# Rescheduling the tail of the attention phase: last output projections, early MLP weight sums and the second MLP unit

A Trainium2 kernel in Tile, reviewed for correctness before it was run.

## The reference

~~~python
import numpy as np
import jax
import jax.numpy as jnp
def _softmax(x, axis=-1):
    return jax.nn.softmax(x, axis=axis)
def _gelu(x):
    return jax.nn.gelu(x, approximate=True)
def _silu(x):
    return jax.nn.silu(x)
def _sigmoid(x):
    return jax.nn.sigmoid(x)
def _layernorm(x, axis=-1, eps=1e-05):
    m = jnp.mean(x, axis=axis, keepdims=True)
    v = jnp.var(x, axis=axis, keepdims=True)
    return (x - m) / jnp.sqrt(v + eps)
def _scatter_add(tgt, idx, src, axis=0):
    return tgt.at[idx].add(src)
def _segment_sum(src, seg, n):
    return jax.ops.segment_sum(src, seg, n)
kernel_name = 'mk_cond_seq_d2_seqx_r2_d6ee20'
def setup_inputs(seed: int=0):
    np.random.seed(seed)
    _w = jnp.asarray
    def _rec_inputs():
        import jax
        import jax.numpy as jnp
        _rk = jax.random.key(seed)
        x = 1.648e-05 + 1 * jax.random.normal(jax.random.fold_in(_rk, 1), (4, 1024, 512), jnp.float32)
        _lenS = 1024 - jax.random.randint(jax.random.fold_in(_rk, 7), (4,), 0, max(1, 1024 // 4) + 1, jnp.int32)
        _lenS2 = 1024 - jax.random.randint(jax.random.fold_in(_rk, 8), (4,), 0, max(1, 1024 // 4) + 1, jnp.int32)
        cond_1024 = 0.00191187 + 0.999416 * jax.random.normal(jax.random.fold_in(_rk, 11), (4, 512), jnp.float32)
        _validS = jnp.arange(1024)[None, :] < _lenS[:, None]
        _validS2 = jnp.arange(1024)[None, :] < _lenS2[:, None]
        _causal = jnp.tril(jnp.ones((1024, 1024), dtype=bool))
        mask_BxSxSx11_ik0 = jnp.where(jnp.ones((4, 1024, 1024, 11), dtype=bool), 0, 1).astype(jnp.int32)
        return (x, cond_1024, mask_BxSxSx11_ik0)
    x, cond_1024, mask_BxSxSx11_ik0 = _rec_inputs()
    def _L0_cond_setup():
        import jax, jax.numpy as jnp
        import numpy as np
        NONGT = 20
        H = 16
        NEG = -9000000000000000.0
        def _gat_attention(self_feat, cond_adj, label_bias, Wq, bq, Wk, bk, Wout, bout):
            B, N, F = self_feat.shape
            ng = min(NONGT, N)
            dh = F // H
            kv = self_feat[:, :ng]
            qh = (self_feat @ Wq.T + bq).reshape(B, N, H, dh)
            kh = (kv @ Wk.T + bk).reshape(B, ng, H, dh)
            aff = jnp.einsum('bnhd,bmhd->bnhm', qh, kh) * (1.0 / np.sqrt(dh))
            mask = cond_adj[:, :, None, :] > 0
            aff = jnp.where(mask, aff, NEG) + label_bias[:, :, None, :]
            w = jax.nn.softmax(aff, axis=-1)
            out_t = jnp.einsum('bnhm,bmf->bnhf', w, kv)
            out = jnp.einsum('bnhf,hgf->bnhg', out_t, Wout) + bout.reshape(H, F // H)
            return out.reshape(B, N, F)
        def _forward(v, q, adj, W_self, b_self, w_bias, b_bias, Wq, bq, Wk, bk, Wout, bout):
            adj_f = adj.astype(jnp.float32)
            exp_v = v
            row_zero = exp_v.sum(-1) == 0
            q_exp = jnp.where(row_zero[..., None], 0.0, q[:, None, :])
            vcq = jnp.concatenate([exp_v, q_exp], axis=-1)
            self_feat = vcq @ W_self.T + b_self
            output = self_feat
            for d in range(2):
                A = adj_f if d == 0 else jnp.swapaxes(adj_f, 1, 2)
                A = A[:, :, :NONGT, :]
                cond = A.sum(-1)
                vb = A @ w_bias + b_bias
                output = output + _gat_attention(self_feat, cond, vb, Wq[d], bq[d], Wk[d], bk[d], Wout[d], bout[d])
            rel = jax.nn.relu(output)
            return exp_v + rel
        key = jax.random.key(seed)
        ks = jax.random.split(key, 8)
        B, N, L, F, Q = (128, 36, 11, 512, 512)
        IN = F + Q
        s = 0.02
        return {'v': jax.random.normal(ks[0], (B, N, F), jnp.float32), 'q': jax.random.normal(ks[1], (B, Q), jnp.float32), 'adj': jax.random.randint(ks[2], (B, N, N, L), 0, 2, jnp.int32), 'W_self': jax.random.normal(ks[3], (F, IN), jnp.float32) * s, 'b_self': jnp.zeros((F,), jnp.float32), 'w_bias': jax.random.normal(ks[4], (L,), jnp.float32) * s, 'b_bias': jnp.zeros((), jnp.float32), 'Wq': jax.random.normal(ks[5], (2, F, F), jnp.float32) * s, 'bq': jnp.zeros((2, F), jnp.float32), 'Wk': jax.random.normal(ks[6], (2, F, F), jnp.float32) * s, 'bk': jnp.zeros((2, F), jnp.float32), 'Wout': jax.random.normal(ks[7], (2, H, F // H, F), jnp.float32) * s, 'bout': jnp.zeros((2, F), jnp.float32)}
    _L0_cond_all = _L0_cond_setup()
    _L0_cond_in = {k: v for k, v in _L0_cond_all.items() if k in ('W_self', 'b_self', 'w_bias', 'b_bias', 'Wq', 'bq', 'Wk', 'bk', 'Wout', 'bout')}
    del _L0_cond_all
    def _L1_cond_setup():
        import jax, jax.numpy as jnp
        import numpy as np
        B, T, DIM = (4, 512, 512)
        COND = 512
        HEADS, DH = (16, 64)
        INNER = HEADS * DH
        MLP = 2048
        EPS = 1e-05
        def _layernorm(x):
            mu = jnp.mean(x, axis=-1, keepdims=True)
            var = jnp.mean(jnp.square(x - mu), axis=-1, keepdims=True)
            return (x - mu) * jax.lax.rsqrt(var + EPS)
        def _modulate(x, shift, scale):
            return x * (1.0 + scale) + shift
        def _attention(x, W_qkv, W_out, b_out):
            Bq, Tq, _ = x.shape
            qkv = x @ W_qkv
            q, k, v = jnp.split(qkv, 3, axis=-1)
            q = q.reshape(Bq, Tq, HEADS, DH)
            k = k.reshape(Bq, Tq, HEADS, DH)
            v = v.reshape(Bq, Tq, HEADS, DH)
            scale = DH ** (-0.5)
            attn = jnp.einsum('bqhd,bkhd->bhqk', q, k) * scale
            attn = jax.nn.softmax(attn, axis=-1)
            out = jnp.einsum('bhqk,bkhd->bqhd', attn, v).reshape(Bq, Tq, INNER)
            return out @ W_out + b_out
        def _ff(x, W1, b1, W2, b2):
            return jax.nn.gelu(x @ W1 + b1, approximate=False) @ W2 + b2
        key = jax.random.key(seed)
        ks = jax.random.split(key, 12)
        s = 0.02
        return {'x': jax.random.normal(ks[0], (B, T, DIM), jnp.float32), 'c': jax.random.normal(ks[1], (B, 1, COND), jnp.float32), 'W_mod': jax.random.normal(ks[2], (COND, 6 * DIM), jnp.float32) * s, 'b_mod': jax.random.normal(ks[3], (6 * DIM,), jnp.float32) * s, 'W_qkv': jax.random.normal(ks[4], (DIM, 3 * INNER), jnp.float32) * s, 'W_out': jax.random.normal(ks[5], (INNER, DIM), jnp.float32) * s, 'b_out': jax.random.normal(ks[6], (DIM,), jnp.float32) * s, 'W1': jax.random.normal(ks[7], (DIM, MLP), jnp.float32) * s, 'b1': jax.random.normal(ks[8], (MLP,), jnp.float32) * s, 'W2': jax.random.normal(ks[9], (MLP, DIM), jnp.float32) * s, 'b2': jax.random.normal(ks[10], (DIM,), jnp.float32) * s}
    _L1_cond_all = _L1_cond_setup()
    _L1_cond_in = {k: v for k, v in _L1_cond_all.items() if k in ('W_mod', 'b_mod', 'W_qkv', 'W_out', 'b_out', 'W1', 'b1', 'W2', 'b2')}
    del _L1_cond_all
    return {'x': x, 'cond_1024': cond_1024, 'mask_BxSxSx11_ik0': mask_BxSxSx11_ik0, 'L0_cond_W_self': _L0_cond_in['W_self'], 'L0_cond_b_self': _L0_cond_in['b_self'], 'L0_cond_w_bias': _L0_cond_in['w_bias'], 'L0_cond_b_bias': _L0_cond_in['b_bias'], 'L0_cond_Wq': _L0_cond_in['Wq'], 'L0_cond_bq': _L0_cond_in['bq'], 'L0_cond_Wk': _L0_cond_in['Wk'], 'L0_cond_bk': _L0_cond_in['bk'], 'L0_cond_Wout': _L0_cond_in['Wout'], 'L0_cond_bout': _L0_cond_in['bout'], 'L1_cond_W_mod': _L1_cond_in['W_mod'], 'L1_cond_b_mod': _L1_cond_in['b_mod'], 'L1_cond_W_qkv': _L1_cond_in['W_qkv'], 'L1_cond_W_out': _L1_cond_in['W_out'], 'L1_cond_b_out': _L1_cond_in['b_out'], 'L1_cond_W1': _L1_cond_in['W1'], 'L1_cond_b1': _L1_cond_in['b1'], 'L1_cond_W2': _L1_cond_in['W2'], 'L1_cond_b2': _L1_cond_in['b2']}
def reference(x, cond_1024, mask_BxSxSx11_ik0, L0_cond_W_self, L0_cond_b_self, L0_cond_w_bias, L0_cond_b_bias, L0_cond_Wq, L0_cond_bq, L0_cond_Wk, L0_cond_bk, L0_cond_Wout, L0_cond_bout, L1_cond_W_mod, L1_cond_b_mod, L1_cond_W_qkv, L1_cond_W_out, L1_cond_b_out, L1_cond_W1, L1_cond_b1, L1_cond_W2, L1_cond_b2):
    import jax
    import jax.numpy as jnp
    def _L0_cond_ref(v, q, adj, W_self, b_self, w_bias, b_bias, Wq, bq, Wk, bk, Wout, bout):
        import jax, jax.numpy as jnp
        import numpy as np
        NONGT = 20
        H = 16
        NEG = -9000000000000000.0
        def _gat_attention(self_feat, cond_adj, label_bias, Wq, bq, Wk, bk, Wout, bout):
            B, N, F = self_feat.shape
            ng = min(NONGT, N)
            dh = F // H
            kv = self_feat[:, :ng]
            qh = (self_feat @ Wq.T + bq).reshape(B, N, H, dh)
            kh = (kv @ Wk.T + bk).reshape(B, ng, H, dh)
            aff = jnp.einsum('bnhd,bmhd->bnhm', qh, kh) * (1.0 / np.sqrt(dh))
            mask = cond_adj[:, :, None, :] > 0
            aff = jnp.where(mask, aff, NEG) + label_bias[:, :, None, :]
            w = jax.nn.softmax(aff, axis=-1)
            out_t = jnp.einsum('bnhm,bmf->bnhf', w, kv)
            out = jnp.einsum('bnhf,hgf->bnhg', out_t, Wout) + bout.reshape(H, F // H)
            return out.reshape(B, N, F)
        def _forward(v, q, adj, W_self, b_self, w_bias, b_bias, Wq, bq, Wk, bk, Wout, bout):
            adj_f = adj.astype(jnp.float32)
            exp_v = v
            row_zero = exp_v.sum(-1) == 0
            q_exp = jnp.where(row_zero[..., None], 0.0, q[:, None, :])
            vcq = jnp.concatenate([exp_v, q_exp], axis=-1)
            self_feat = vcq @ W_self.T + b_self
            output = self_feat
            for d in range(2):
                A = adj_f if d == 0 else jnp.swapaxes(adj_f, 1, 2)
                A = A[:, :, :NONGT, :]
                cond = A.sum(-1)
                vb = A @ w_bias + b_bias
                output = output + _gat_attention(self_feat, cond, vb, Wq[d], bq[d], Wk[d], bk[d], Wout[d], bout[d])
            rel = jax.nn.relu(output)
            return exp_v + rel
        return _forward(v, q, adj, W_self, b_self, w_bias, b_bias, Wq, bq, Wk, bk, Wout, bout)
    def _L1_cond_ref(x, c, W_mod, b_mod, W_qkv, W_out, b_out, W1, b1, W2, b2):
        import jax, jax.numpy as jnp
        import numpy as np
        B, T, DIM = (4, 512, 512)
        COND = 512
        HEADS, DH = (16, 64)
        INNER = HEADS * DH
        MLP = 2048
        EPS = 1e-05
        def _layernorm(x):
            mu = jnp.mean(x, axis=-1, keepdims=True)
            var = jnp.mean(jnp.square(x - mu), axis=-1, keepdims=True)
            return (x - mu) * jax.lax.rsqrt(var + EPS)
        def _modulate(x, shift, scale):
            return x * (1.0 + scale) + shift
        def _attention(x, W_qkv, W_out, b_out):
            Bq, Tq, _ = x.shape
            qkv = x @ W_qkv
            q, k, v = jnp.split(qkv, 3, axis=-1)
            q = q.reshape(Bq, Tq, HEADS, DH)
            k = k.reshape(Bq, Tq, HEADS, DH)
            v = v.reshape(Bq, Tq, HEADS, DH)
            scale = DH ** (-0.5)
            attn = jnp.einsum('bqhd,bkhd->bhqk', q, k) * scale
            attn = jax.nn.softmax(attn, axis=-1)
            out = jnp.einsum('bhqk,bkhd->bqhd', attn, v).reshape(Bq, Tq, INNER)
            return out @ W_out + b_out
        def _ff(x, W1, b1, W2, b2):
            return jax.nn.gelu(x @ W1 + b1, approximate=False) @ W2 + b2
        mod = jax.nn.silu(c) @ W_mod + b_mod
        sh_msa, sc_msa, g_msa, sh_mlp, sc_mlp, g_mlp = jnp.split(mod, 6, axis=-1)
        x = x + g_msa * _attention(_modulate(_layernorm(x), sh_msa, sc_msa), W_qkv, W_out, b_out)
        x = x + g_mlp * _ff(_modulate(_layernorm(x), sh_mlp, sc_mlp), W1, b1, W2, b2)
        return x
    x = _L0_cond_ref(x, cond_1024, mask_BxSxSx11_ik0, L0_cond_W_self, L0_cond_b_self, L0_cond_w_bias, L0_cond_b_bias, L0_cond_Wq, L0_cond_bq, L0_cond_Wk, L0_cond_bk, L0_cond_Wout, L0_cond_bout)
    x = _L1_cond_ref(x, cond_1024[:, None, :], L1_cond_W_mod, L1_cond_b_mod, L1_cond_W_qkv, L1_cond_W_out, L1_cond_b_out, L1_cond_W1, L1_cond_b1, L1_cond_W2, L1_cond_b2)
    return x
_drawn_inputs = setup_inputs
def setup_inputs(seed=0):
    import zlib
    import numpy as np
    out = dict(_drawn_inputs(seed))
    spreads = {'L0_cond_b_self': (0.0, 0.1),
     'L0_cond_bq': (0.0, 0.1),
     'L0_cond_bk': (0.0, 0.1),
     'L0_cond_bout': (0.0, 0.1)}
    factors = {'L1_cond_b_mod': 8.0, 'L1_cond_b_out': 8.0, 'L1_cond_b1': 8.0, 'L1_cond_b2': 8.0}
    for name, (base, spread) in spreads.items():
        noise = np.random.default_rng([zlib.crc32(name.encode()), seed]).standard_normal(out[name].shape)
        drawn = base * np.exp(spread * noise) if base else spread * noise
        out[name] = jnp.asarray(drawn.astype(out[name].dtype))
    for name, factor in factors.items():
        out[name] = (out[name] * factor).astype(out[name].dtype)
    return out
~~~

## The kernel before

This version passed the check below.

Parts that the change does not touch are left out, as marked.

~~~python
from contextlib import ExitStack
import numpy as np
import concourse.bacc as bacc
import concourse.bass as bass
import concourse.tile as tile
from concourse import mybir
from concourse._compat import with_exitstack
from concourse.bass_utils import run_bass_kernel_spmd
from concourse.masks import make_identity
F32 = mybir.dt.float32
I32 = mybir.dt.int32
AF = mybir.ActivationFunctionType
ALU = mybir.AluOpType
AX = mybir.AxisListType
PSUM = bass.MemoryType.PSUM
P = 128
S = 1024
F = 512
FC = F // P
NT = S // P
GH, GD, NG, NL = 16, 32, 20, 11
GHC = P // GD
GCH = GH // GHC
NEG = 9000000000000000.0
H, D = 16, 64
INNER = H * D
MLP = 2048
MC = MLP // P
NGRP = 4
EPS = 1e-05
# ... lines 31 to 57 left out
):
    nc = tc.nc
    B = cond.shape[0]
    NTA = B * NT
    KV = B * NG
# ... lines 63 to 69 left out
    cst = ctx.enter_context(tc.tile_pool(name="cst", bufs=1))
    ident = cst.tile([P, P], F32, name="ident")
    make_identity(nc, ident)
    eps = cst.tile([P, 1], F32, name="eps")
# ... lines 74 to 76 left out
    N_VEC = FC + 2 * FC + 2 * FC + MC + 6 * FC
    V_SELF, V_K, V_Q, V_1, V_MOD = 0, FC, 3 * FC, 5 * FC, 5 * FC + MC
    vecs = cst.tile([P, N_VEC], F32, name="vecs")
    modT = cst.tile([P, 4 * FC, B], F32, name="modT")
    SH_A, SC_A, SH_M, SC_M = 0, FC, 2 * FC, 3 * FC
    gates = cst.tile([P, F], F32, name="gates")
    mv1 = cst.tile([P, NTA, 2], F32, name="mv1")
    mv2 = cst.tile([P, NTA, 2], F32, name="mv2")
    rs1 = cst.tile([P, NTA], F32, name="rs1")
    rs2 = cst.tile([P, NTA], F32, name="rs2")
    nm1 = cst.tile([P, NTA], F32, name="nm1")
    nm2 = cst.tile([P, NTA], F32, name="nm2")
    def statistics(xt, mv, pool):
        st = pool.tile([P, 6], F32, name="st", tag="st", bufs=2)
# ... lines 91 to 101 left out
    with ExitStack() as gctx:
        KC0 = GH * 2 * NG // P
        HF = GH * NG
        gp = gctx.enter_context(tc.tile_pool(name="gp", bufs=1))
        kp = gp.tile([P, B, FC, 2 * HF], F32, name="kp")
        qbB = gp.tile([P, B, 2 * HF], F32, name="qbB")
        vb = gp.tile([P, B, KC0, P], F32, name="vb")
        qrB = gp.tile([P, B, F], F32, name="qrB")
        bsB = gp.tile([P, F], F32, name="bsB")
        wx = gp.tile([P, FC, F], F32, name="wx")
        scT = gp.tile([P, FC, 32], F32, name="scT")
        wb = gp.tile([P, NL], F32, name="wb")
        bb = gp.tile([P, 1], F32, name="bb")
        bmB = gp.tile([P, F], F32, name="bmB")
        boB = gp.tile([P, F], F32, name="boB")
        with ExitStack() as sctx:
            sp = sctx.enter_context(tc.tile_pool(name="sp", bufs=1))
            sps = sctx.enter_context(tc.tile_pool(name="sps", bufs=4, space=PSUM))
            mps = sctx.enter_context(tc.tile_pool(name="mps", bufs=2, space=PSUM))
            vcq = sp.tile([KV, 2 * F], F32, name="vcq")
            cnd = sp.tile([B, F], F32, name="cnd")
# ... lines 123 to 127 left out
            wq_in = sp.tile([P, FC, F], F32, name="wq_in")
            for t, src in ((wx, w_selfT[:F]), (wq_in, w_selfT[F:])):
                nc.sync.dma_start(t, src.rearrange("(c p) f -> p c f", p=P))
            rows = sp.tile([N_VEC, P], F32, name="rows")
# ... lines 132 to 140 left out
            for d in range(2):
                for src in (gwkT, gwq, gwoT):
                    t = sp.tile([P, FC, F], F32, name=f"w{d}", tag=f"w{len(ws)}")
                    nc.sync.dma_start(t, src[d].rearrange("(c p) f -> p c f", p=P))
                    ws.append(t)
            gboB = sp.tile([KV, 2, F], F32, name="gboB")
# ... lines 147 to 151 left out
            pv = sps.tile([P, F], F32, name="pv", tag="s")
            nc.tensor.transpose(pv[:, :N_VEC], rows, ident[:N_VEC, :N_VEC])
            nc.vector.tensor_copy(vecs, pv[:, :N_VEC])
            silu = sp.tile([B, F], F32, name="silu")
            nc.scalar.activation(silu, cnd, AF.Silu)
            condT = sp.tile([P, FC, B], F32, name="condT")
            nc.vector.memset(scT, 0.0)
            for t, src in ((condT, cnd), (scT[:, :, :B], silu)):
                pc = sps.tile([P, FC, B], F32, name="pc", tag="s")
# ... lines 161 to 163 left out
            pq = sps.tile([P, F], F32, name="pq", tag="s")
# ... lines 165 to 168 left out
            qrows = sp.tile([B, F], F32, name="qrows")
            nc.vector.tensor_copy(qrows, pq[:B])
            for b in range(B):
                pr = sps.tile([P, F], F32, name="pr", tag="s")
                nc.tensor.matmul(pr, lhsT=one_hot(0, b), rhs=qrows, start=True, stop=True)
                evac(b, qrB[:, b, :], pr)
            nz = sp.tile([KV, 1], F32, name="nz")
# ... lines 176 to 178 left out
            vcqT = sp.tile([P, 2 * FC, KV], F32, name="vcqT")
            for h in range(2):
                pt = sps.tile([P, FC, P], F32, name="pt", tag="s")
# ... lines 182 to 185 left out
            sfT = sp.tile([P, FC, KV], F32, name="sfT")
            for c in range(FC):
                pf = sps.tile([P, F], F32, name="pf", tag="s")
# ... lines 189 to 200 left out
            spr = sp.tile([KV, B, 2, GH, 2, NG], F32, name="spr")
# ... lines 202 to 208 left out
            own = sp.tile([P, KC0, GHC, GD], F32, name="own")
            nc.gpsimd.memset(own, 1.0)
            W2 = 2 * NG
            skip = P - (GHC - 1) * W2
            for at, sign in ((0, 1), (W2 - 1, -1)):
                nc.gpsimd.affine_select(
                    out=own,
                    in_=own,
# ... lines 217 to 223 left out
            for d in range(2):
                wk, wq, wo = ws[3 * d : 3 * d + 3]
                pk = sps.tile([P, GCH, KV], F32, name="pk", tag="s")
# ... lines 227 to 235 left out
                po = sps.tile([P, F], F32, name="pvr", tag="s")
# ... lines 237 to 240 left out
                v = sp.tile([KV, F], F32, name="vrow", tag="vrow", bufs=2)
                nc.vector.tensor_tensor(v, po[:KV], gboB[:, d, :], ALU.add)
                vrow.append(v)
                kh = sp.tile([P, GCH, KV], F32, name="kh", tag="kh", bufs=2)
# ... lines 245 to 250 left out
                kbd = sp.tile([P, GCH, B, GHC, NG], F32, name="kbd", tag="kbd", bufs=2)
                nc.gpsimd.memset(kbd, 0.0)
                for h in range(GHC):
                    q = slice(GD * h, GD * (h + 1))
# ... lines 255 to 259 left out
                for c in range(GCH):
                    flat = kbd[:, c].rearrange("p b h m -> p (b h m)")
                    for f in range(FC):
                        pw = sps.tile([P, B, GHC, NG], F32, name="pw", tag="s")
# ... lines 264 to 271 left out
                    pb = sps.tile([P, B, GHC, NG], F32, name="pb", tag="s")
# ... lines 273 to 280 left out
            for b in range(B):
                pv2 = mps.tile([P, KC0, P], F32, name="pv2", tag="m")
# ... lines 283 to 292 left out
        rp = ctx.enter_context(tc.tile_pool(name="rp", bufs=1, side="right", reuse_waits="tile"))
        qp = ctx.enter_context(tc.tile_pool(name="qp", bufs=1, side="right", reuse_waits="tile"))
        VB = 4
        xl, hT, wqk, wv, qT, kT, w1g, part = {}, {}, {}, {}, {}, {}, {}, {}
        NORM = ((x1d, mv1, rs1, nm1, SH_A, SC_A), (x2d, mv2, rs2, nm2, SH_M, SC_M))
        def norm_load(st, k):
            for i in range(k * VB, (k + 1) * VB):
                t = rp.tile([P, F], F32, name="xl", tag="xl", bufs=VB)
# ... lines 301 to 315 left out
        def norm_T(st, k, c, bank, on_act=True):
            sh, sc = NORM[st][4:]
            b = k * VB // NT
            if st == 1 and k > 0:
                hT[st, k] = hT[st, 0]
            elif c == 0:
                hT[st, k] = rp.tile([P, FC, VB * P], F32, name="hT", tag="hT", bufs=2)
# ... lines 323 to 328 left out
            if on_act:
                nc.scalar.activation(hT[st, k][:, c, :], pt, AF.Identity, scale=scale, bias=shift)
            else:
                nc.vector.tensor_scalar(hT[st, k][:, c, :], pt, scale, shift, ALU.mult, ALU.add)
        def load_w(held, key, tag, src, cols):
            t = rp.tile([P, FC, 2, P], F32, name=tag, tag=tag, bufs=1 if tag == "wv" else 2)
# ... lines 335 to 344 left out
        def mm_qk(b, gp, k, n, half, bank):
            held = (qT, kT)[k]
            if (b, gp) not in held:
                held[b, gp] = qp.tile([P, S], F32, name="qk"[k] + "T", tag="qk"[k] + "T", bufs=2)
            if half == 0:
                part["qk", k, n] = bank("pqk")
            pt = part["qk", k, n]
            for c in (2 * half, 2 * half + 1):
                nc.tensor.matmul(
# ... lines 354 to 359 left out
            if half == 1:
                if k == 0:
                    nc.scalar.mul(qT[b, gp][:, n * F : (n + 1) * F], pt, float(D**-0.5))
                else:
                    o = kT[b, gp].rearrange("p (c m k) -> p m k c", c=4, m=NT)
                    nc.scalar.copy(o[:, n * 4 : n * 4 + 4], pt.rearrange("p (m k c) -> p m k c", c=4, k=32))
        HB = F // 2
# ... lines 367 to 376 left out
        def seven(get, short, lhs, rhs, nk, room, done, nq=2, view=lambda t: t):
# ... lines 378 to 396 left out
            def last():
                s6 = room() if room else s5[0]
                nc.vector.tensor_tensor(s6, view(b), view(s5[0]), ALU.add)
                done(1, 1, s6)
# ... lines 401 to 416 left out
        def with_two(**kw):
# ... lines 418 to 425 left out
            ]
        ex, tx = {}, {}
        PIECE = {0: (0, 0), 1: (0, 1), 3: (1, 1), 6: (1, 0)}
        SUM_A, SUM_B = {4: 0, 5: 1, 2: 2}, {4: 0, 5: 1, 3: 2}
        def weight_sums(e, key, w, home):
            ex[key] = home()
            o = [ex[key][:, k * HB : (k + 1) * HB].rearrange("p (c f) -> p c f", c=2) for k in range(3)]
            sums_a(e, o, w[:, :2, 0, :], w[:, 2:, 0, :], w[:, :2, 1, :], w[:, 2:, 1, :])
        def of_weights(key, w, which, c):
            if which in SUM_A:
                at = SUM_A[which] * HB + c * P
                return ex[key][:, at : at + P]
            h, f = PIECE[which]
            return w[:, 2 * f + c, h, :]
        def row_sums(b):
            tx[b] = xp.tile([P, 6, F], F32, name="tx", tag="tx")
# ... lines 442 to 444 left out
            def one():
                nc.vector.tensor_tensor(o[0], b12, b11, ALU.subtract)
                nc.vector.tensor_tensor(o[1], b22, o[0], ALU.subtract)
            def two(k, e=nc.gpsimd):
                if k == 0:
                    e.tensor_tensor(b12, b22, b12, ALU.subtract)
                else:
                    e.tensor_tensor(o[2], b21, o[1], ALU.subtract)
            return one, two
# ... lines 454 to 459 left out
        def mlp_rows():
            h = hT[1, 0]
            if "mlp" not in tx:
                tx["mlp"] = xp.tile([P, 6, F], F32, name="tx", tag="tx")
            o = [tx["mlp"][:, k, :].rearrange("p (c r) -> p c r", c=2) for k in range(3)]
            sums_b(nc.gpsimd, o, h[:, :2, :HB], h[:, :2, HB:], h[:, 2:, :HB], h[:, 2:, HB:])
        def mlp_weights(e, i, home):
            weight_sums(e, i, w1g[i], home)
        def up_lhs(p):
            return lambda which, q, c: of_weights(2 * p + q, w1g[2 * p + q], which, c)
# ... lines 470 to 487 left out
        wp = gctx.enter_context(tc.tile_pool(name="wp", bufs=2, reuse_waits="tile"))
        ps = gctx.enter_context(tc.tile_pool(name="ps", bufs=1, space=PSUM))
        xs, adjs, xT, nzs, pfs, pas, sf, sfT2, msk, wts, att_t, softs = ({} for _ in range(12))
        def g_load(i):
            xs[i] = wp.tile([P, F], F32, name="xs", tag="xs", bufs=7)
            nc.sync.dma_start(xs[i], x[i * P : (i + 1) * P, :])
            adjs[i] = wp.tile([P, 2, NG * NL], I32, name="a", tag="a", bufs=2)
            for d in range(2):
                nc.sync.dma_start(adjs[i][:, d, :], adj[d, i * P : (i + 1) * P, :])
        def g_sum(i):
            nzs[i] = wp.tile([P, 1], F32, name="nz", tag="nz", bufs=4)
            junk = wp.tile([P, F], F32, name="junk", tag="junk", bufs=1)
# ... lines 500 to 502 left out
        def g_start(i):
            pfs[i] = ps.tile([P, F], F32, name="pf", tag="pf", bufs=2)
# ... lines 505 to 507 left out
            nc.vector.tensor_scalar(nz, nz, 0.0, None, ALU.not_equal)
            nc.vector.scalar_tensor_tensor(pfs[i], qrB[:, i // NT, :], nz, bsB, ALU.mult, ALU.add)
        def g_startscores(i):
            pas[i] = ps.tile([P, 2, F], F32, name="pa", tag="pa")
            if i == 0:
                for n in range(2):
                    opened(pas[i][:, n, :])
            nc.scalar.copy(pas[i][:, :, :HF], qbB[:, i // NT, :].rearrange("p (n k) -> p n k", n=2))
        def g_xT(i):
            pt = ps.tile([P, FC, P], F32, name="pt", tag="tr")
            for c in range(FC):
                nc.tensor.transpose(pt[:, c, :], xs[i][:, c * P : (c + 1) * P], ident)
            xT[i] = wp.tile([P, FC, P], F32, name="xT", tag="xT")
# ... lines 521 to 528 left out
        def g_selfout(i):
            sf[i] = wp.tile([P, F], F32, name="sf", tag="sf", bufs=4)
            nc.scalar.copy(sf[i], pfs.pop(i))
        def g_selfT(i):
            pt = ps.tile([P, FC, P], F32, name="pt2", tag="tr")
            for c in range(FC):
                nc.tensor.transpose(pt[:, c, :], sf[i][:, c * P : (c + 1) * P], ident)
            sfT2[i] = wp.tile([P, FC, P], F32, name="sfT2", tag="sfT2", bufs=1)
            nc.scalar.copy(sfT2[i], pt)
        def g_mask1(i):
            af = wp.tile([P, 2 * NG, NL], F32, name="af", tag="af", bufs=1)
            nc.gpsimd.tensor_copy(af.rearrange("p m l -> p (m l)"), adjs.pop(i).rearrange("p d k -> p (d k)"))
            ab = wp.tile([P, 2 * NG, NL], F32, name="ab", tag="ab", bufs=1)
            nc.gpsimd.tensor_tensor(ab, af, wb.unsqueeze(1).to_broadcast([P, 2 * NG, NL]), ALU.mult)
            msk[i] = af, ab
        def g_mask2(i):
            af, ab = msk[i]
            on, add, mul = (wp.tile([P, 2 * NG], F32, name=n, tag=n) for n in ("on", "add", "mul"))
# ... lines 547 to 552 left out
        def g_scores(i):
            b = i // NT
            for n in range(2):
                for c in range(FC):
# ... lines 557 to 565 left out
        def g_soft1(i):
            t = wp.tile([P, GH, 2 * NG], F32, name="t", tag="t", bufs=1)
# ... lines 568 to 575 left out
        def g_soft2(i):
            t = softs[i]
            nc.gpsimd.tensor_tensor(t, t, msk.pop(i)[1].unsqueeze(1).to_broadcast([P, GH, 2 * NG]), ALU.add)
        flat = [P, 2 * GH, NG]
        def g_soft3(i):
            mx = wp.tile([P, 2 * GH], F32, name="mx", tag="mx")
# ... lines 582 to 586 left out
        def g_soft5(i):
            sm = wp.tile([P, 2 * GH], F32, name="sm2", tag="sm2")
# ... lines 589 to 591 left out
            wts[i] = wp.tile([P, 2 * GH, NG], F32, name="wts", tag="wts", bufs=1)
            nc.gpsimd.tensor_tensor(wts[i], tm, sm.unsqueeze(2).to_broadcast(flat), ALU.mult)
        def g_weightsT(i):
            att_t[i] = wp.tile([P, KC0, P], F32, name="wT", tag="wT", bufs=1)
            w = wts.pop(i).rearrange("p h m -> p (h m)")
            pt = ps.tile([P, KC0, P], F32, name="pt3", tag="wt")
# ... lines 598 to 601 left out
        def g_startattend(i):
            pos[i] = ps.tile([P, F], F32, name="po", tag="po")
# ... lines 604 to 606 left out
        def g_attend(i):
            for k in range(KC0):
                at = k * 3 * GD
                nc.tensor.matmul(
                    pos[i][:, at : at + P],
                    lhsT=att_t[i][:, k, :],
                    rhs=vb[:, i // NT, k, :],
                    start=False,
                    stop=(k == KC0 - 1),
# ... lines 616 to 622 left out
        CW = F // 2
        def g_modload(r):
# ... lines 625 to 629 left out
            mods[r] = wp.tile([P, FC, 4, CW], F32, name="wm", tag="wm", bufs=1)
# ... lines 631 to 633 left out
        def g_mod(r):
            kind, half = divmod(r, 2)
            pm = ps.tile([P, F], F32, name="pm", tag="tr")
            for c in range(FC):
                for k in range(4):
                    nc.tensor.matmul(
                        pm[32 * k : 32 * (k + 1), :CW],
                        lhsT=scT[:, c, :],
                        rhs=mods[r][:, c, k if kind == 0 else k // 2, :],
                        start=(c == 0),
                        stop=(c == FC - 1),
# ... lines 645 to 652 left out
            mrow = wp.tile([P, F], F32, name="mrow", tag="junk", bufs=1)
            nc.scalar.copy(mrow[:, :CW], pm[:, :CW])
            pt = ps.tile([P, 2, 4, 32], F32, name="ptm", tag="tr")
# ... lines 656 to 668 left out
        def bank_l0(name):
            return ps.tile([P, F], F32, name=name, tag="tr")
        def bank_pf(name):
            return ps.tile([P, F], F32, name=name, tag="pf", bufs=2)
# ... lines 673 to 676 left out
        for s in range(-4, NTA + 2):
            if s == -4:
                for i in range(5):
                    g_load(i)
            else:
                do(g_load, s + 4)
            if s in (1, 7, 13, 23):
# ... lines 684 to 711 left out
            if s == 12:
                rstd(rs1, mv1, nm1, 0, NT)
            if s in (14, 21):
                norm_load(0, s // 7 - 2)
# ... lines 716 to 724 left out
    xp = ctx.enter_context(tc.tile_pool(name="xp", bufs=1, side="right", reuse_waits="tile"))
    vp = ctx.enter_context(tc.tile_pool(name="vp", bufs=1, side="right", reuse_waits="tile"))
    octx = ctx.enter_context(ExitStack())
    op_ = octx.enter_context(tc.tile_pool(name="op", bufs=1, side="right", reuse_waits="tile"))
    pctx = ctx.enter_context(ExitStack())
    ps = pctx.enter_context(tc.tile_pool(name="ps2", bufs=1, space=PSUM))
    with ExitStack() as actx:
        ap_ = actx.enter_context(tc.tile_pool(name="ap", bufs=1, reuse_waits="tile"))
        MM = dict(tag="mm", bufs=2)
        q1, q2 = (ps.tile([P, F], F32, name=n, tag=n) for n in ("q1", "q2"))
        two_banks = {"ma": q2, "mb": q1, "mc": q1, "md": q2}
        NP = 2 * NGRP
        GW = 2 * P
        U = 32
        KC = S // P
        QB = 256
        QT = QB // P
        NB = S // QB
        wout, gate = {}, {}
        vt, oT, xr, wn, wd, wT = {}, {}, {}, {}, {}, {}
        def bank(name):
            return ps.tile([P, F], F32, name=name, **MM)
# ... lines 747 to 750 left out
        def load_out(b, g):
            t = op_.tile([P, 2, F], F32, name="wout", tag="wout", bufs=1)
            nc.sync.dma_start(t, w_out[g * GW : (g + 1) * GW, :].rearrange("(c p) f -> p c f", p=P))
            wout[b, g] = t
        def gate_out(b, g):
            t = wout[b, g]
            for p in range(2):
                nc.gpsimd.tensor_tensor(t[:, p, :], t[:, p, :], gate[b][0], ALU.mult)
        def load_rows(b, n):
            t = op_.tile([P, F], F32, name="xr", tag="xr", bufs=NT)
            nc.sync.dma_start(t, x1d[b * NT + n])
            xr[b, n] = t
        def gate_rows(b, n):
            nc.gpsimd.tensor_tensor(xr[b, n], xr[b, n], gate[b][1], ALU.add)
        def gates_of(b):
            got = []
            for k in range(2):
                t = op_.tile([P, F], F32, name=f"gate{k}", tag=f"gate{k}")
# ... lines 769 to 771 left out
        def short():
            return op_.tile([P, F], F32, name="s", tag="s", bufs=1)
        def home_ex():
            return xp.tile([P, 3 * HB], F32, name="ex", tag="ex", bufs=1)
        def qk_sums(b, gp):
            weight_sums(nc.gpsimd, ("qk", b, gp), wqk[b, gp], home_ex)
        def v_sums(b, g):
            weight_sums(nc.gpsimd, ("v", b, g), wv[b, g], home_ex)
        def keys_of(t):
            return t.rearrange("p (m k c) -> p m k c", c=4, k=32)
        def keys_at(b, gp, j):
            return kT[b, gp].rearrange("p (c m k) -> p m k c", c=4, m=NT)[:, 4 * j : 4 * j + 4]
        def qk_steps(b, gp):
            def room():
                return keys_at(b, gp, 1)
            def done(i, j, t):
                for k, held in enumerate((qT, kT)):
                    if (b, gp) not in held:
                        held[b, gp] = qp.tile([P, S], F32, name="qk"[k] + "T", tag="qk"[k] + "T", bufs=2)
                if i == 0:
                    nc.scalar.mul(qT[b, gp][:, j * F : (j + 1) * F], t, float(D**-0.5))
                elif j == 0:
                    nc.scalar.copy(keys_at(b, gp, 0), keys_of(t))
            return with_two(
                get=two_banks.get, short=short, nk=2, nq=1, room=room, done=done, view=keys_of,
                lhs=lambda which, q, c: of_weights(("qk", b, gp), wqk[b, gp], which, c),
                rhs=lambda which, q, c: of_rows(b, which, c),
            )
        def v_steps(b, g):
            def at(i, j):
                if (b, g) not in vt:
                    vt[b, g] = vp.tile([P, NT, GW], F32, name="v", tag="v", bufs=2)
# ... lines 804 to 814 left out
        def attend(b, gp, k):
            po = ps.tile([P, QB], F32, name="pav", **MM)
# ... lines 817 to 827 left out
            if k == 0:
                oT[b, gp] = op_.tile([P, S], F32, name="oT", tag="oT", bufs=3)
            nc.scalar.copy(
                oT[b, gp][:, k * QB : (k + 1) * QB].rearrange("p (t u q) -> p u t q", t=QT, u=4),
                po.rearrange("p (u t q) -> p u t q", t=QT, u=4),
            )
        def project(b, g, n):
            po = ps.tile([P, F], F32, name="pout", **MM)
            for p in range(2):
                nc.tensor.matmul(
                    po,
                    lhsT=oT[b, 2 * g + p][:, n * P : (n + 1) * P],
                    rhs=wout[b, g][:, p, :],
                    start=(p == 0),
# ... lines 842 to 845 left out
            if g == NGRP - 1:
                i = b * NT + n
                statistics(t, mv2[:, i, :], op_)
                nc.sync.dma_start(x2d[i], t)
        def scores(b, gp, t):
            sc = [ps.tile([P, S], F32, name="psc", tag="sc", bufs=2) for _ in range(2)]
            for n in range(2):
                for j in range(2):
                    q = slice(j * D, (j + 1) * D)
                    nc.tensor.matmul(
                        sc[j][:, n * F : (n + 1) * F],
                        lhsT=qT[b, gp][q, t * P : (t + 1) * P],
                        rhs=kT[b, gp][q, n * F : (n + 1) * F],
                        start=True,
                        stop=True,
                    )
            return sc
        def largest(sc):
            mx = ap_.tile([P, 1], F32, name="mx", tag="mx", bufs=4)
            nc.vector.tensor_reduce(mx, sc, axis=AX.X, op=ALU.max, negate=True)
            return mx
        def weights(sc, mx):
            w = ap_.tile([P, S], F32, name="w", tag="w", bufs=4)
            sm = ap_.tile([P, 1], F32, name="sm", tag="sm", bufs=4)
            nc.scalar.activation(w, sc, AF.Exp, bias=mx, accum_out=sm)
            return w, sm
        def scaled(j, w, sm):
            nc.vector.reciprocal(sm, sm)
            if j == 0:
                nc.scalar.mul(w, w, sm)
            else:
                nc.gpsimd.tensor_scalar(w, w, sm, None, ALU.mult)
        def turn(b, gp, t, j):
            k, at = divmod(t, QT)
            if at == 0:
                wd[j] = ap_.tile([P, 4 * KC, QT, U], F32, name="wd", tag=f"wd{j}", bufs=2)
                if j == 0:
                    wT[b, gp, k] = ap_.tile([P, 2, 4, KC, QT * U], F32, name="wT", tag="wT", bufs=2)
            nc.vector.transpose(wd[j][:, :, at, :], wn.pop((b, gp, t, j)).rearrange("p (m k) -> p m k", k=U))
            if at == QT - 1:
                flat = wd[j].rearrange("p m t q -> p (m t q)")
                for u in range(4):
                    nc.sync.dma_start(
                        wT[b, gp, k][:, j, u].rearrange("p m q -> p (m q)"), flat[U * u : U * (u + 1), :]
                    )
        def home_q(tag):
            return lambda: qp.tile([P, S], F32, name="ex", tag=tag, bufs=2)
        def home_v():
            return vp.tile([P, NT, GW], F32, name="hs", tag="v", bufs=2)
        def halves():
            two = [ps.tile([P, S], F32, name="up", tag="sc", bufs=2) for _ in range(2)]
            return {n: two[k // 2][:, k % 2 * F : (k % 2 + 1) * F] for k, n in enumerate(("ma", "mb", "mc", "md"))}
        fill = []
        NS = B * NP * NT
        LAG = 4
        chain = []
        def add(lo, hi, units, place, f, *args):
            fill.append((lo, hi, units, place, lambda: f(*args)))
        def add_steps(lo, hi, units, steps):
            for k, f in enumerate(steps):
                chain.append(len(fill))
                add(lo + k, hi + k, units * (1 if k == 3 else 2), 2, f)
        ORDER = (
            ("qk", 0, -5, -5), ("v", 0, -1, 0), ("qk", 1, 2, 3), ("qk", 2, 8, 11), ("v", 1, 9, 16), ("qk", 3, 16, 19),
            ("qk", 4, 24, 27), ("v", 2, 25, 31), ("qk", 5, 32, 35), ("qk", 6, 40, 43), ("v", 3, 40, 47), ("qk", 7, 48, 48),
        )
        ends = {"qk": [None, None], "v": []}
        behind = []
        for b in range(B):
            s0 = b * NP * NT
            for kind, n, lo, hi in ORDER:
                if b == 0 and lo < 8:
                    if (kind, n) == ("qk", 0):
                        ends[kind] = ends[kind][1:]
                        continue
                    lo, hi = (0, 0) if kind == "v" else (4, 4)
                units, load, sums, steps = (
                    (1, load_qk, qk_sums, qk_steps) if kind == "qk" else (1.05, load_v, v_sums, v_steps)
                )
                if b > 0 or lo >= 8:
                    old = ends[kind].pop(0)
                    if old is not None:
# ... lines 928 to 931 left out
                add(-1, -1, 0, 4, sums, b, n)
                add_steps(s0 + lo, s0 + hi, units, steps(b, n))
                ends[kind].append(chain[-1])
            for gp in range(NP):
                g, p = divmod(gp, 2)
                at = s0 + gp * NT
                if gp == 0 and b > 0:
                    for h, (ld, rws, tr) in enumerate(
# ... lines 940 to 947 left out
                    add(at - 6, at - 6, 0, 4, lambda b=b, made=made: (made.extend(row_sums(b)), made[0]()))
                    add(at - 5, at - 5, 0, 4, lambda made=made: made[1](0))
                    add(at - 4, at - 4, 0, 4, lambda made=made: made[1](1, nc.vector))
                for k in range(NB):
                    lo = at + QT * k + LAG
                    add(lo, lo + (lo < NS - 8), 2, 1, attend, b, gp, k)
                if p == 1:
                    for n in range(NT):
                        lo = at + max(QT * (n // 2) + LAG + 2 + (g == 0), 7)
                        add(lo, min(at + 19, NS + 4 + n), 1, 2, project, b, g, n)
                if gp == 0:
                    lo = max(at - 1, 0)
                    add(lo, lo, 0.5, 2, gates_of, b)
                    for n in range(NT):
                        lo = at + (1 + n if b == 0 else 14 + n // 2)
                        add(lo, lo, 0, 0, load_rows, b, n)
                        add(lo + 1, lo + 1, 0, 4, gate_rows, b, n)
                if p == 0:
                    add(at + 12, at + 12, 0, 0, load_out, b, g)
                    add(at + 13, at + 13, 0, 4, gate_out, b, g)
        add(3, 3, 0, 4, rstd, rs1, mv1, nm1, NT, NTA)
        add(NS - 20, NS - 20, 0, 4, rstd, rs2, mv2, nm2, 0, 3 * NT)
        add(NS - 16, NS - 16, 0, 0, norm_load, 1, 0)
        for n in range(VB):
            add(NS - 15 + n, NS - 15 + n, 0, 4, norm_row, 1, n, True)
        for c in range(FC):
            add(NS - 11 + c // 2, NS - 11 + c // 2, 0.4, 3, norm_T, 1, 0, c, bank_q)
        def put_w1(i, t):
            w1g[i] = t
            for k in range(2):
                col = k * MLP // 2 + i * P
                nc.sync.dma_start(t[:, :, k, :], w1[:, col : col + P].rearrange("(c p) f -> p c f", p=P))
        def put_w1_rows():
            t = rp.tile([P, FC, VB * P], F32, name="w1h", tag="hT", bufs=2)
            for k in range(2):
                put_w1(3 + k, t[:, :, k * HB : (k + 1) * HB].rearrange("p c (k f) -> p c k f", k=2))
        for i in range(3):
            add(NS - 12 + i, NS - 12 + i, 0, 0, load_w1, i, "wqk" if i < 2 else "wv")
        add(NS - 7, NS - 7, 0, 0, put_w1_rows)
        add(NS - 8, NS - 8, 0, 4, mlp_rows)
        for i in range(3):
            at = NS - (10, 9, 6)[i]
            add(at, at, 0, 4, mlp_weights, nc.gpsimd, i, home_q("qk"[i - 1] + "T") if i > 0 else home_ex)
        def room0():
            hs[0] = hs.get(0) or home_v()
            return hidden(0, 1, 1)
        def done0(i, j, t):
            hs[0] = hs.get(0) or home_v()
            if (i, j) != (1, 1):
                nc.scalar.copy(hidden(0, i, j), t)
        first_unit = with_two(
            get=two_banks.get, short=short, lhs=up_lhs(0), rhs=up_rhs, nk=2, room=room0, done=done0
        )
        add_steps(NS - 7, NS - 5, 1, first_unit)
        where = [f[0] for f in fill]
        inside = set(chain)
# ... lines 1004 to 1013 left out
        def order_chain():
            used = load_of(k for k in range(len(fill)) if k not in inside)
            best = {0: (0, ())}
            for s in range(-8, NS):
                new = {}
                for n, (cost, at) in best.items():
# ... lines 1020 to 1038 left out
        def order_others():
            used = load_of(range(len(fill)))
            moved = True
            while moved:
                moved = False
                for k, (lo, hi, units, _, _) in enumerate(fill):
                    if k in inside or units == 0:
                        continue
# ... lines 1047 to 1050 left out
                    used[where[k]] = used[where[k]][0] - u, used[where[k]][1] - n
                    to = min(range(lo, hi + 1), key=gain)
                    if gain(to) < gain(where[k]) - 1e-9:
                        where[k] = to
# ... lines 1055 to 1065 left out
        for ks in kinds.values():
            for k, w in zip(ks, sorted(where[k] for k in ks)):
                where[k] = w
        def emit(a, b):
            for s in range(a, b):
                for _, k in sorted((f[3], k) for k, f in enumerate(fill) if where[k] == s):
# ... lines 1072 to 1074 left out
        for k in range(2):
            more_sums(k, nc.vector)
        emit(-3, 0)
        before = None
        for s in range(NS + 1):
            if before is not None:
                turn(*before[0], 0)
            while later:
                later.pop(0)()
            if s < NS:
                b, r = divmod(s, NP * NT)
                gp, t = divmod(r, NT)
                sc = scores(b, gp, t)
                mx = [largest(sc[j]) for j in range(2)]
# ... lines 1089 to 1093 left out
            before = None
            if s < NS:
                scaled(1, *ws[1])
                for j in range(2):
                    wn[(*now[0], j)] = ws[j][0]
                before = now
            if s < NS:
                emit(s, s + 1)
        sc_banks = halves()
        late = []
        second = with_four(
            get=sc_banks.get, short=short, lhs=up_lhs(1), rhs=up_rhs, nk=2,
            room=None,
            done=lambda i, j, t: late.append((i, j, t)),
        )
        for k in (0, 3):
            second[k]()
        put_w1(5, home_q("qT")().rearrange("p (c k f) -> p c k f", c=FC, k=2))
        mlp_weights(nc.vector, 3, home_q("kT"))
        for i in range(2):
            for j in range(2):
                gelu(0, i, j, hidden(0, i, j))
        emit(NS, NS + 2)
        for k in (1, 2, 4, 5, 6):
            second[k]()
        emit(NS + 2, NS + 4)
        hs[1] = home_v()
        for i, j, t in late:
            gelu(1, i, j, t)
    with ExitStack() as mctx:
        mp = mctx.enter_context(tc.tile_pool(name="mp", bufs=1, reuse_waits="tile"))
        hs[2] = mp.tile([P, NT, HB], F32, name="hs2")
        hs[3] = mp.tile([P, NT, HB], F32, name="hs3")
        for i in (6, 7):
            put_w1(i, mp.tile([P, FC, 2, P], F32, name=f"w1_{i}"))
        for i in range(4, MC // 2):
            mlp_weights(nc.vector, i, lambda: mp.tile([P, 3 * HB], F32, name="ex", tag="ex", bufs=4))
        emit(NS + 4, NS + 24)
        octx.close()
        pctx.close()
        mp2 = mctx.enter_context(tc.tile_pool(name="mp2", bufs=1, reuse_waits="tile"))
        ps = mctx.enter_context(tc.tile_pool(name="ps3", bufs=1, space=PSUM))
        w2s = [mp2.tile([P, 4, F], F32, name=f"w2_{k}") for k in range(4)]
        for k in (0, 2, 1, 3):
            nc.sync.dma_start(w2s[k], w2[k * F : (k + 1) * F, :].rearrange("(c p) f -> p c f", p=P))
        w2x = [mp2.tile([P, 3, 4, HB], F32, name=f"w2x{k}") for k in range(2)]
        for p in range(4):
            hx[p] = mp2.tile([P, 3, 2, HB], F32, name=f"hx{p}")
        up_banks, dn_banks = (
            {n: ps.tile([P, F], F32, name=n + x) for n in ("ma", "mb", "mc", "md")} for x in "ud"
# ... lines 1144 to 1165 left out
        def short():
            return mp2.tile([P, F], F32, name="s", tag="s", bufs=2)
# ... lines 1168 to 1170 left out
        for k in range(NB2):
            b = k * VB // NT
            nxt = k + 1
            if nxt < NB2:
                norm_load(1, nxt)
            for p in range(2 if k == 0 else 0, 4):
                for f in with_four(
                    get=up_banks.get, short=short, lhs=up_lhs(p), rhs=up_rhs, nk=2,
# ... lines 1179 to 1181 left out
                if k == 0:
                    j = p - 2
                    o = [w2x[j][:, n] for n in range(3)]
                    q, r = w2s[j], w2s[2 + j]
                    sums_b((nc.gpsimd, nc.vector)[j], o, q[:, :, :HB], q[:, :, HB:], r[:, :, :HB], r[:, :, HB:])
                    up_sums(j)
                up_sums(p)
                if p == 1 and k == 1:
                    rstd(rs2, mv2, nm2, 3 * NT, NTA)
                if p == 2 and nxt < NB2:
                    norm_rows(1, nxt)
            def between():
                if nxt < NB2:
                    for c in range(FC):
                        norm_T(1, nxt, c, new_bank, on_act=False)
                if k * VB % NT == 0:
                    pg = spread(2, b, new_bank("pg"))
                    nc.vector.tensor_copy(gate2, pg)
                    pg = spread(3, b, new_bank("pg"))
                    nc.vector.tensor_copy(bias2, pg)
                for n in range(VB):
                    i = k * VB + n
                    rows2[n] = rp.tile([P, F], F32, name="x2", tag="xl", bufs=VB)
# ... lines 1205 to 1207 left out
                for n in range(VB):
                    nc.gpsimd.tensor_tensor(rows2[n], rows2[n], bias2, ALU.add)
            def dn_done(i, j, t):
                y = t if (i, j) == (1, 1) else short()
                g = gate2[:, j * HB : (j + 1) * HB].unsqueeze(1).to_broadcast([P, 2, HB])
                nc.vector.tensor_tensor(
# ... lines 1214 to 1234 left out
):
# ... lines 1236 to 1265 left out
    for name, a in ins.items():
        a = np.ascontiguousarray(a)
        arrays[f"in_{name}"] = a
        args.append(nc.dram_tensor(f"in_{name}", a.shape, mybir.dt.from_np(a.dtype), kind="ExternalInput").ap())
    args.append(nc.dram_tensor("out_0", (nb * s, f), F32, kind="ExternalOutput").ap())
# ... lines 1271 to 1275 left out
~~~

## The change

The change tightens the hand-over from attention to the MLP. The sums for the fourth W1 block move from a Vector call after the score loop to a GpSimd filler at step NS-4, held in a spare slot of the `oT` tag because both `kT` slots are taken at that time. The last group's eight projections get fixed steps right behind the `attend` calls that feed them. The seven steps of the second MLP unit are interleaved with those remaining attend and project steps, so that TensorE has independent work while copies and DMAs finish.

~~~diff
--- before.py
+++ after.py
@@ -889,8 +889,10 @@
                         wT[b, gp, k][:, j, u].rearrange("p m q -> p (m q)"), flat[U * u : U * (u + 1), :]
                     )
         def home_q(tag):
             return lambda: qp.tile([P, S], F32, name="ex", tag=tag, bufs=2)
+        def home_o():
+            return op_.tile([P, S], F32, name="ex", tag="oT", bufs=3)
         def home_v():
             return vp.tile([P, NT, GW], F32, name="hs", tag="v", bufs=2)
         def halves():
             two = [ps.tile([P, S], F32, name="up", tag="sc", bufs=2) for _ in range(2)]
@@ -953,9 +955,12 @@
                     add(lo, lo + (lo < NS - 8), 2, 1, attend, b, gp, k)
                 if p == 1:
                     for n in range(NT):
                         lo = at + max(QT * (n // 2) + LAG + 2 + (g == 0), 7)
-                        add(lo, min(at + 19, NS + 4 + n), 1, 2, project, b, g, n)
+                        hi = at + 19
+                        if at == NS - NT:
+                            lo = hi = NS + (-2, -1, -1, 0, 1, 1, 3, 3)[n]
+                        add(lo, hi, 1, 2, project, b, g, n)
                 if gp == 0:
                     lo = max(at - 1, 0)
                     add(lo, lo, 0.5, 2, gates_of, b)
                     for n in range(NT):
@@ -984,11 +989,12 @@
         for i in range(3):
             add(NS - 12 + i, NS - 12 + i, 0, 0, load_w1, i, "wqk" if i < 2 else "wv")
         add(NS - 7, NS - 7, 0, 0, put_w1_rows)
         add(NS - 8, NS - 8, 0, 4, mlp_rows)
-        for i in range(3):
-            at = NS - (10, 9, 6)[i]
-            add(at, at, 0, 4, mlp_weights, nc.gpsimd, i, home_q("qk"[i - 1] + "T") if i > 0 else home_ex)
+        for i in range(4):
+            at = NS - (10, 9, 6, 4)[i]
+            home = (home_ex, home_q("qT"), home_q("kT"), home_o)[i]
+            add(at, at, 0, 4, mlp_weights, nc.gpsimd, i, home)
         def room0():
             hs[0] = hs.get(0) or home_v()
             return hidden(0, 1, 1)
         def done0(i, j, t):
@@ -1105,19 +1111,22 @@
             get=sc_banks.get, short=short, lhs=up_lhs(1), rhs=up_rhs, nk=2,
             room=None,
             done=lambda i, j, t: late.append((i, j, t)),
         )
-        for k in (0, 3):
+        for k in (0, 1, 3):
             second[k]()
+        emit(NS, NS + 1)
         put_w1(5, home_q("qT")().rearrange("p (c k f) -> p c k f", c=FC, k=2))
-        mlp_weights(nc.vector, 3, home_q("kT"))
+        second[2]()
+        emit(NS + 1, NS + 2)
         for i in range(2):
             for j in range(2):
                 gelu(0, i, j, hidden(0, i, j))
-        emit(NS, NS + 2)
-        for k in (1, 2, 4, 5, 6):
+        second[4]()
+        emit(NS + 2, NS + 3)
+        for k in (5, 6):
             second[k]()
-        emit(NS + 2, NS + 4)
+        emit(NS + 3, NS + 4)
         hs[1] = home_v()
         for i, j, t in late:
             gelu(1, i, j, t)
     with ExitStack() as mctx:
~~~

## The check

The check is the build for the chip, then a run in the instruction-level simulator with its race detector on. The run must end, and the outputs must be finite and agree with the reference within bounds. The ways it can end:

A. it passes
B. a data race: two accesses to the same memory (SBUF, PSUM or DRAM) that nothing orders, a PSUM bank conflict among them
C. a semaphore race: a wait that different increments can meet, or an increment or clear that is not ordered with a wait and can change what the wait sees
D. deadlock or hang: instructions wait on each other for ever, whether the build finds the cycle, the simulator stops, or the run times out
E. NaN or inf turns up in an output or on the way
F. wrong values: finite, but they differ from the reference by more than the check allows
G. a read of memory that was never written or still holds another tile's data, or an access out of bounds
H. the build refuses the kernel: no space, an operand or instruction that the hardware rules do not allow, or a check of the builder such as low-precision accumulation
I. the chip stops the program with an error

## The review, before the run

Sizes: B=4, NP=8, NT=8, so NS=256. The last head pair is (3,7), with `at`=248=NS-NT.

**1. Lifetime of `ex[3]` (highest risk).**
- Before, the tile came from `home_q("kT")`. Pool `qp` is entered on `ctx` and lives to the end of the kernel.
- Now it comes from `op_.tile([P, S], F32, name="ex", tag="oT", bufs=3)`. `op_` belongs to `octx`, and `octx.close()` runs just before `mp2` is opened.
- The readers do not stop there. `up_lhs(1)` selects blocks 2 and 3 through `of_weights(2 * p + q, ...)`, which returns `ex[key][:, at : at + P]` for products 2, 4 and 5.
- The MLP loop runs `for p in range(2 if k == 0 else 0, 4)`, so p=1 is executed again for every k≥1.
- Only blocks 4..7 get new sums, in `for i in range(4, MC // 2)`. No visible line recomputes or copies `ex[3]`.
- `ex[0]` (`xp`), `ex[1]` and `ex[2]` (`qp`) all outlive the loop. `ex[3]` alone does not.

Does `mp2` reuse those bytes?
- `w2s` takes 32 KiB per partition, `w2x` 24, `hx` 24, and `s` 4, plus whatever the omitted lines add.
- `rp`, `qp`, `xp` and `vp` hold about 83 KiB, `mp` 36 and `cst` about 4.
- With about 208 KiB usable, `mp2` fits only by taking over the roughly 38 KiB of `op_`. The explicit close exists for that.

The likely effect is a cycle:
- A tile's release depends on all its accessors, here including the p=1 matmuls at k=1 and later.
- Some `mp2` tile cannot get its bytes until that release.
- The later p=1 matmuls need the up banks drained through `short()` in `mp2`. They also need the earlier hidden rows consumed by the down product, which uses `w2s`, `w2x` and `hx`.
- So the release waits for matmuls, the matmuls wait for `mp2`, and `mp2` waits for the release.

If the builder instead rejects a tile of a closed pool, it is a refusal. If neither happens, the read meets foreign bytes or an unordered write.

**2. Rotation of tag `oT`.** The order is (3,4), (3,5), (3,6), (3,7), `ex[3]`. `attend(3,7,0)` and the sums both sit at 252, with place 1 before place 4, so (3,7) comes first. They take the slots of (3,4) and (3,5), last read by `project(3,2,n)` at 251 or earlier. Safe.

**3. Pinned projections.** `attend(3,7,k)` sits at 252, 254, 256 and 258. The projections sit at 254, 255, 255, 256, 257, 257, 259 and 259, each after attend k=n//2. `load_out(3,3)` is at 252 and `gate_out` at 253, both before 254. `wout` has one buffer, and its old readers end by 251. Safe.

**4. `w1g[3]`.** `put_w1_rows` is at NS-7 and the sums at NS-4, with no use of `ex[3]` before the second unit. Safe.

**5. `qT` and `kT` slots.** `ex[1]` at 247 and `ex[2]` at 250 follow the last scores of (3,6). `w1g[5]` follows the last scores of (3,7). Safe.

**6. Second unit.** The order 0,1,3,2,4,5,6 keeps 0, 1, 2 in sequence. Step 3 was already run both before step 1 (the old tail) and after step 2 (the MLP loop). It uses the `sc` banks, while attend and project use `mm`. The step bodies are not shown, so a small doubt remains.

**7. `hs[1]`.** `home_v()` still follows `attend(3,7,3)`, emitted by `emit(NS + 2, NS + 3)`. Safe.

**8. `late` tiles.** The output kept in `short()` is read by `gelu(1, ...)` before `octx.close()`. Safe.

**9. Closures and numerics.** `home` is bound through `*args`, so there is no late binding. The arithmetic is unchanged; only the engine for block 3 differs.

The place that deserves the least trust is `home_o` set against `octx.close()`.

A 6%, B 8%, C 1%, D 48%, E 2%, F 6%, G 9%, H 19%, I 1%.

Forecast: D.

## The result

The version deadlocked.

~~~text
DeadlockException: Deadlock detected!
  line 1280, in kernel: with tile.TileContext(nc) as tc:
~~~

## The repair

A later version passed the same check. Against the failing version:

~~~diff
--- before.py
+++ after.py
@@ -1120,18 +1120,21 @@
         emit(NS + 1, NS + 2)
         for i in range(2):
             for j in range(2):
                 gelu(0, i, j, hidden(0, i, j))
         second[4]()
         emit(NS + 2, NS + 3)
         for k in (5, 6):
             second[k]()
         emit(NS + 3, NS + 4)
+        held = home_q("kT")()
+        nc.gpsimd.tensor_copy(held[:, : 3 * HB], ex[3][:, : 3 * HB])
+        ex[3] = held
         hs[1] = home_v()
         for i, j, t in late:
             gelu(1, i, j, t)
     with ExitStack() as mctx:
         mp = mctx.enter_context(tc.tile_pool(name="mp", bufs=1, reuse_waits="tile"))
         hs[2] = mp.tile([P, NT, HB], F32, name="hs2")
         hs[3] = mp.tile([P, NT, HB], F32, name="hs3")
         for i in (6, 7):
             put_w1(i, mp.tile([P, FC, 2, P], F32, name=f"w1_{i}"))
~~~

## Why

**The lines.** `home_o` puts the sums of W1 block 3 in a pool that is closed before their last reader.
- `return op_.tile([P, S], F32, name="ex", tag="oT", bufs=3)` takes the tile from `op_`, which is entered on `octx`.
- `octx.close()` runs before `mp2` is opened.
- The MLP loop has `for p in range(2 if k == 0 else 0, 4)`, so p=1 runs again on every trip with k≥1. `up_lhs(1)` selects blocks 2 and 3, and `of_weights` returns a slice of `ex[3]` for products 2, 4 and 5.
- New sums are made only `for i in range(4, MC // 2)`, so nothing shown replaces `ex[3]`.

**The space, in KiB per partition.** About 208 are usable (the Trainium skill, "SBUF — State Buffer").
- The long-lived pools hold about 83: `rp` 36, `qp` 16, `xp` 15, `vp` 16. `cst` adds about 4 and `mp` 36. That leaves about 85.
- The shown tiles of `mp2` need 84: `w2s` 32, `w2x` 24, `hx` 24, `s` 4.
- `op_` covers about 38 of those 85: `xr` 16, `oT` 12, `wout` 4, the gates 4, `s` 2.

So about 37 of the 38 must be reused, and a 4 KiB `oT` slot cannot escape.

**Code order.**
1. `ex[3]` is written by the filler at NS-4.
2. `octx.close()` follows.
3. The waiter is the first write of the `mp2` tile that lands on the slot.
4. The holder is `ex[3]`. It is released only after all its accessors, the last being the p=1 matmuls of the final trip. These come after the waiter.

**The cycle.** The waiter needs the release of `ex[3]`. The release needs the p=1 matmuls of k≥1, and those need `mp2`. On trip k=0, `short()` serves the up steps, while `w2s`, `w2x` and `hx` serve the down product. At k=1, p=0 rewrites hidden rows that the k=0 down product must have read, and its up banks must drain before p=1 reuses them. As far as the shown lines tell, the p=1 matmuls depend on whichever `mp2` tile is the waiter. The scheduling done on leaving `with tile.TileContext(nc) as tc:` then has nothing to issue, and "Deadlock detected!" follows.

**The repair.** All three lines belong to it.
- `held = home_q("kT")()` takes a slot in `qp`, which lives to the end. `ex[2]` has the slot of `kT` (3,6), so this is the slot of `kT` (3,7), last read by the scores of step 255.
- `nc.gpsimd.tensor_copy(held[:, : 3 * HB], ex[3][:, : 3 * HB])` copies the 768 columns that are ever read.
- `ex[3] = held` redirects later lookups, since `of_weights` reads `ex[key]` when called. The second unit's steps are already emitted with the old tile.

The last accessor of the `op_` tile is now the copy, ahead of `octx.close()`, so its release no longer depends on the MLP loop. This cures the fault and does not just silence the check.

The repair leaves the pinned projections, the interleaved steps and the early GpSimd sums in place, and the later version passed. They are not the cause.

**Not settled.** The message names no tile. Which `mp2` tile waits is unknown, and the omitted lines of the MLP loop and `with_four` hide some links of the cycle.

## On a chip

The fault stops the build, so no program reaches a chip. Waits of this form could not be met there either, and the Trainium skill, "Debugging Trainium Hangs", lists an unsatisfiable set of dependencies as a cause of hangs. Without the wait, by the code, an `mp2` tile would overwrite sums that the p=1 matmuls still read, giving wrong values (not run).

## The review in hindsight

The review named both the cause and the letter. The deciding step was following the readers of `ex[3]` past the attention block: "p=1 is executed again for every k≥1", set against "`octx.close()` runs just before `mp2` is opened". The space sum then showed that `mp2` had to reuse the bytes of `op_`, which turned a long lifetime into a circular wait. The repair moves exactly that tile into `qp`.

Its other findings hold up in the later version, which keeps the projection steps, the slot rotation and the order 0, 1, 3, 2, 4, 5, 6.

One real gap is that it never closed the choice between a cycle, a refusal and a stale read. It left 19% on H and 9% on G. Two steps would have narrowed the choice between a cycle and a stale read. The first is that the sum leaves only about 1 KiB of `op_` untouched, so the 4 KiB slot must be hit. The second is to place the first `mp2` write before the last read of `ex[3]` in code order, with a release that depends on all accessors. The review has both in outline, since it says that `mp2` fits only by taking over `op_` and states the release rule and the circle. Neither step rules out a builder that refuses a tile of a closed pool.

## What to carry to other kernels

When a tile moves to another pool, list every reader to the end of the kernel, including later loops that look it up through a dictionary, and compare the last one with the point where the pool closes. Before using a spare slot, check that its pool outlives that reader. If a later pool must reuse the space and the late reader depends on the tile that takes it, the build deadlocks, as here. Copying the tile into a long-lived slot before the close, and pointing the later readers at the copy, broke the cycle here.
